# Layer with causal distance attention, causal softmax attention and gated feed-forwards

A Trainium2 kernel in raw Bass, and a series of changes to it. Each change is traced through the code, then its result is given.

The kernel runs eight sequences of 1024 tokens through a distance attention, a gated feed-forward, a sixteen-head causal softmax attention and a second feed-forward. Every engine builds its own queue with `schedule`, which steps a quarter counter `u`, emits `attention(u)` and then resumes each stage's generator whose next quarter has come. Stage matmuls share two PSUM banks, `side`, whose use `place` plans ahead, while the softmax attention rotates its scores through `max_bank` and `exp_bank` and accumulates in `o_bank`. Queries and keys are split into three bf16 parts, stored to `parts_dram` by `sp_proj3` and gathered by `sp_stack` into three rotating pairs `ks[r]` and `qs[r]`. All order between engines comes from explicit semaphores with running counts.

## The inputs

The reference program's inputs, by name, type and shape:

~~~text
L0_attn_a_x: float32 [8, 1024, 256]
L0_attn_a_wq: float32 [256, 256]
L0_attn_a_bq: float32 [256]
L0_attn_a_wk: float32 [256, 256]
L0_attn_a_bk: float32 [256]
L0_attn_a_wv: float32 [256, 256]
L0_attn_a_bv: float32 [256]
L0_attn_a_wo: float32 [256, 256]
L0_attn_a_bo: float32 [256]
L0_attn_a_w3d: float32 [3, 256]
L0_attn_a_b3d: float32 [3]
L0_attn_b_Wkqv: float32 [16, 256, 48]
L0_attn_b_bkqv: float32 [16, 48]
L0_ffn_W_r: float32 [256, 256]
L0_ffn_W_k: float32 [256, 256]
L0_ffn_W_v: float32 [256, 256]
L0_ffn_mu_r: float32 [256]
L0_ffn_mu_k: float32 [256]
~~~

## The kernel

This version passes the check below. Parts that the changes do not touch are left out, as marked.

~~~python
from contextlib import ExitStack
import concourse.bass as bass
from concourse import mybir
F32 = mybir.dt.float32
BF16 = mybir.dt.bfloat16
ALU = mybir.AluOpType
ACT = mybir.ActivationFunctionType
AX = mybir.AxisListType
P = 128
B, S, C = 8, 1024, 256
H, HD = 16, 16
NT = S // P
NC = C // P
HALF = S // 2
TPH = HALF // P
GH = 4
NG = H // GH
H8 = P // HD
NHT = H // H8
EPS = 1e-5
SCALE = HD ** -0.5
TINY = 1e-18
LOWEST = -3.0e38
VC = C + 4
POS, ONE = C, C + 3
VW = HD + 1
HI, MID, LO = 0, 1, 2
K_SLOTS = (HI, MID, LO, HI, MID, HI)
Q_SLOTS = (HI, HI, HI, MID, MID, LO)
KROWS = HD * len(K_SLOTS)
SROWS = KROWS + 2
MAX_BANKS, EXP_BANKS = 3, 2
STACKS = 3
N_STACK_DMA = 9
KEY_PIECES = [(kt, P * kt, HALF) for kt in range(TPH)] + \
             [(kt, max(HALF, P * kt), S) for kt in range(NT)]
DIAGONAL = [q0 == P * kt for kt, q0, _ in KEY_PIECES]
NTH_DIAGONAL = [sum(DIAGONAL[:m]) for m in range(len(KEY_PIECES))]
QUERY_PIECES = [(i, 0, P * (i + 1)) for i in range(TPH)] + \
               [(i, 0, HALF) for i in range(TPH, NT)] + \
               [(i, HALF, P * (i + 1)) for i in range(TPH, NT)]
NP = len(KEY_PIECES)
assert NP == len(QUERY_PIECES) == 12
NS = NG * NP
LEAD = NP + 2
PIECES = B * NS
SLOTS = PIECES + LEAD + 4
GROUPS = B * NG
X_BUFFERS = 3
XO = 16
QUARTERS = 4 * SLOTS
TURN = 4 * NS
ATT1, FFN2, FFN4, PROJ3 = -44, 50, 82, 114
FIRST = {("att1", 0): -220, ("ffn2", 0): -126, ("proj3", 0): -74,
         ("att1", 1): -28, ("ffn2", 1): 66, ("proj3", 1): 114}
OUTPUT_AT = [4 * (LEAD + TPH + 1) + 1, 4 * (LEAD + NP + 1) + 1]
LN_HALF = {"att1": 8, "ffn2": 16, "ffn4": 16, "proj3": 12}
STAGES = []
for n in range(B + 2):
    if n < B:
        STAGES += [(FIRST.get((s, n), TURN * (n - 1) + at), s, n, 0)
                   for s, at in (("att1", ATT1), ("ffn2", FFN2), ("proj3", PROJ3))]
    if 2 <= n <= B:
        STAGES += [(TURN * (n - 1) + FFN4, "ffn4", n - 2, 0)]
STAGES += [(start + LN_HALF[s], s, n, 1) for start, s, n, _ in STAGES]
STAGES += [(OUTPUT_AT[h] + 4 * NP * (GROUPS - 1) + 10, "ffn4", B - 1, h) for h in range(2)]
STAGES.sort()
LN_AT = {stage[1:]: q for q, stage in enumerate(STAGES)}
FFN_AT = {key: f for f, key in enumerate([stage[1:] for stage in STAGES if stage[1] in ("ffn2", "ffn4")])}
def halves_before(stage, n, h):
    return sum(1 for item in STAGES[:LN_AT[stage, n, h]] if item[1] in ("ffn2", "ffn4"))
PIECE_TIME = [2 + (q1 - q0) // P for _, q0, q1 in KEY_PIECES] + [5, 5, 5]
PIECE_AT = [34 + sum(PIECE_TIME[:p]) for p in range(NP + 4)]
def attended_from(t):
    return t + 2 if t < TPH else TPH + t + 2
JOBS = {"ln": [("tr", c, 12 + c, 1, 1, 2) for c in range(NC)],
        "att1": [("values1", t, 16 + t + TPH * (t // TPH), 1, 1, 2) for t in range(NT)] +
                [("positions", k, 29 + k, 1, 1, 1) for k in range(6)] +
                [("attend", t, PIECE_AT[attended_from(t)] + 2, t // 2 + 1, 1, 2) for t in range(NT)],
        "ffn": [("keys", j, 24 + 2 * j, 2, 1, 1) for j in range(2)] +
               [("receptance", j, 31 + 2 * j, 2, 1, 1) for j in range(2)] +
               [("products", j, 36 + 2 * j, 2, 1, 2) for j in range(2)],
        "proj3": [("project", j, 24 + 3 * j, 2, 1, 1) for j in range(8)] +
                 [("values3", j, 26 + 6 * j, 2, 3, 2) for j in range(4)]}
def stage_jobs(s, n, h):
    jobs = [((name, s, n, h, k), *when) for name, k, *when in JOBS["ln"]]
    body = "ffn" if s in ("ffn2", "ffn4") else s
    if body == "ffn" or h == 0:
        jobs += [((name, s, n, h, k), *when) for name, k, *when in JOBS[body]]
    return jobs
def place():
# ... lines 92 to 96 left out
    parts.sort(key=lambda part: part[0])
    rows = [(4 * NP * (g + 1) + 1, ("maxima", g)) for g in range(GROUPS)]
    rows += [(OUTPUT_AT[h] + 4 * NP * g + 5, ("output", g, h)) for g in range(GROUPS) for h in range(2)]
    rows.sort()
    quarters, bank, emptied, late = {}, {}, {}, []
    free, before, shift, u = [BEGIN, BEGIN], BEGIN, 0, BEGIN
    while parts or rows:
        while rows and rows[0][0] <= u and min(free) <= u:
            key = rows.pop(0)[1]
            k = free.index(min(free))
            quarters[key], bank[key], emptied[key] = [u], k, u + 2
            free[k] = u + 2
        if parts:
            at, key, k, last = parts[0]
            regained = max(0, shift - max(0, at - before) // 4)
            if at + regained <= u and (k > 0 or min(free) <= u):
                parts.pop(0)
                before, shift = at, max(regained, u - at)
                late.append((at, shift))
                if k == 0:
                    bank[key] = free.index(min(free))
# ... lines 118 to 122 left out
        u += 1
    return quarters, bank, emptied, late
NEVER = 10 ** 6
BEGIN = STAGES[0][0]
PARTS_AT, BANK, EMPTIED_AT, LATE = place()
BANK[0,], BANK[1,] = 0, 1
END = max(EMPTIED_AT.values()) + 20
WRITTEN_AT = {}
# ... lines 131 to 133 left out
def clock(start):
    return lambda k: WRITTEN_AT[start + k]
P1_AT = [sum(S - P * j for j in range(kt)) for kt in range(NT)]
P1_COLS = sum(S - P * j for j in range(NT))
def bass_hybrid(nc, x, wq, bq, wk, bk, wv, bv, wo, bo, w3d, b3d, wkqv, bkqv, w_r, w_k, w_v,
                mu_r, mu_k, out):
    parts_dram = nc.dram_tensor("parts_dram", [B, 2, NHT, 3, HD, H8, S], BF16, kind="Internal").ap()
    nc.disable_value_cache = True
    with ExitStack() as ctx:
        def sb(name, shape, dt=F32):
            return ctx.enter_context(nc.sbuf_tensor(name, shape, dt))
        def psum(name):
            return ctx.enter_context(nc.psum_tensor(name, [P, HALF], F32))
        def sem(name):
            return ctx.enter_context(nc.semaphore(name))
        side = [psum(f"side{k}") for k in range(2)]
        max_bank = [psum(f"max_bank{k}") for k in range(MAX_BANKS)]
        exp_bank = [psum(f"exp_bank{k}") for k in range(EXP_BANKS)]
        o_bank = psum("o_bank")
        ident = sb("ident", [P, P])
# ... lines 154 to 164 left out
        BV, MUR, MUK, BKQ = 0, 2, 4, 6
# ... lines 166 to 185 left out
        v3 = [sb(f"v3{k}", [P, NT, H, VW]) for k in range(2)]
        ks = [sb(f"ks{r}", [SROWS, GH, S], BF16) for r in range(STACKS)]
        qs = [sb(f"qs{r}", [SROWS, GH, S], BF16) for r in range(STACKS)]
        piece_max = sb("piece_max", [P, GH, NP])
        neg_max = sb("neg_max", [P, 2, GH, NT], BF16)
# ... lines 191 to 227 left out
        part_stored = [sem(f"part_stored{k}") for k in range(2)]
        stack_ready = [sem(f"stack_ready{r}") for r in range(STACKS)]
        max_full, max_free, c_step, negmax_ready, negmaxT_full, negmaxT_ready, crow_ready = (
            sem(n) for n in ("max_full", "max_free", "c_step", "negmax_ready", "negmaxT_full",
# ... lines 232 to 242 left out
        def dve_statistics(at, s, n, h):
# ... lines 244 to 246 left out
            for t in range(TPH):
# ... lines 248 to 255 left out
                elif t == 0:
                    dve.wait_ge(xb_added, 8 * n + 2 * (NG - 1) + h + 1)
                last = dve.bn_stats(st[:, r, t, :], src[:, TPH * h + t, :])
            last.then_inc(ln_step, 1)
# ... lines 260 to 281 left out
        def act_transposed(at, s, n, h):
            act, q = nc.scalar, LN_AT[s, n, h]
            for c in range(NC):
                yield EMPTIED_AT["tr", s, n, h, c]
                act.wait_ge(tr_full, 2 * q + c + 1)
                if c == 0:
                    if s == "att1":
                        act.wait_ge(v3_full, 4 * n)
                    else:
                        act.wait_ge(v1_full, 8 * (n + 1 if s == "ffn2" else min(n + 3, B)) if s != "proj3" else 0)
                    if halves_before(s, n, h):
                        act.wait_ge(xr_ready, halves_before(s, n, h))
# ... lines 294 to 296 left out
        def pe_transposed(s, n, h):
            q = LN_AT[s, n, h]
            for c in range(NC):
                yield PARTS_AT["tr", s, n, h, c][0]
                nc.tensor.wait_ge(xh_ready, TPH * (q + 1))
                bank = side_job(("tr", s, n, h, c), xt_ready, 2 * q + c + 1)
                for t in range(TPH):
                    mm = nc.tensor.transpose(bank[:, P * t:P * (t + 1)], xh[:, t, P * c:P * (c + 1)],
                                             ident[:, :])
                mm.then_inc(tr_full, 1)
        def dve_att1(at, n):
            dve = nc.vector
            def values(t):
                dve.wait_ge(v1_full, 8 * n + t + 1)
                dve.tensor_tensor(vp[:, t, 0:C + 3], side_of("values1", "att1", n, 0, t)[:, 0:C + 3], bias_vp[:, :],
                                  ALU.add).then_inc(vp_ready, 1)
            def negate(h):
                dve.wait_ge(vp_ready, 8 * n + TPH * (h + 1))
                if n > 0:
                    dve.wait_ge(p1_exp, NP * n)
                dve.tensor_scalar(neg_pos[:, TPH * h:TPH * (h + 1), :],
                                  vp[:, TPH * h:TPH * (h + 1), POS:POS + 3], -1.0, None,
                                  ALU.mult).then_inc(neg_ready, 1)
            def distance(p):
                kt, q0, q1 = KEY_PIECES[p]
                w = q1 - q0
                dve.wait_ge(sum_ready, NP * n + p + 1)
                dve.wait_ge(third_ready, NP * n + p + 1)
                dve.scalar_tensor_tensor(out=sq[:, p % 2, 0, 0:w], in0=sq[:, p % 2, 0, 0:w],
                                         scalar=TINY, in1=sq[:, p % 2, 2, 0:w],
                                         op0=ALU.max, op1=ALU.add).then_inc(dist2_ready, 1)
            def residual(t):
                bank = side_of("attend", "att1", n, 0, t)
                dve.wait_ge(pv1_full, 8 * n + t + 1)
                dve.reciprocal(rinv1[:, t:t + 1], bank[:, ONE:ONE + 1]).then_inc(rinv_done, 1)
                dve.wait_ge(rinv_done, 8 * n + t + 1)
                res = xs[n % X_BUFFERS][:, t, :]
                dve.scalar_tensor_tensor(out=res, in0=bank[:, 0:C], scalar=rinv1[:, t:t + 1], in1=res,
                                         op0=ALU.mult, op1=ALU.add).then_inc(x1_done, 1)
            for t in range(NT):
                yield EMPTIED_AT["values1", "att1", n, 0, t]
                values(t)
                if t % TPH == TPH - 1:
                    yield EMPTIED_AT["values1", "att1", n, 0, t] + 1
                    negate(t // TPH)
            for p in range(NP + 3):
                for t in range(NT):
                    if attended_from(t) == p:
                        yield EMPTIED_AT["attend", "att1", n, 0, t]
                        residual(t)
                if p < NP:
                    yield at(PIECE_AT[p + 1])
                    distance(p)
        def act_att1(at, n):
            act = nc.scalar
            def positions(c, h):
                k = 3 * h + c
                act.wait_ge(pb_full, 6 * n + k + 1)
                act.activation(pb[:, c, HALF * h:HALF * (h + 1)], side_of("positions", "att1", n, 0, k)[:, :],
                               ACT.Copy).then_inc(pb_ready, 1)
            def square(p, c):
                kt, q0, q1 = KEY_PIECES[p]
                w = q1 - q0
                if c == 0:
                    act.wait_ge(neg_ready, 2 * n + kt // TPH + 1)
                    act.wait_ge(pb_ready, 6 * n + (3 if q1 <= HALF else 6))
                    act.wait_ge(p1_exp, NP * n + max(0, p - 1))
                    if p == 0 and halves_before("att1", n, 0):
                        act.wait_ge(tm_ready, 2 * halves_before("att1", n, 0))
                mm = act.activation(sq[:, p % 2, c, 0:w], pb[:, c, q0:q1], ACT.Square,
# ... lines 367 to 371 left out
            def transform(p, k):
# ... lines 373 to 379 left out
                elif k == 1:
                    act.wait_ge(log_done, NP * n + p + 1)
                    act.activation(d, d, ACT.Exp, scale=0.5).then_inc(dist_done, 1)
                else:
                    if p == 0:
                        act.wait_ge(pv1_full, 8 * n)
                    act.wait_ge(dist_done, NP * n + p + 1)
                    act.activation(p1[:, at:at + w], d, ACT.Exp, scale=-SCALE).then_inc(p1_exp, 1)
            for k in range(6):
                yield EMPTIED_AT["positions", "att1", n, 0, k]
                positions(k % 3, k // 3)
            for p in range(NP + 1):
# ... lines 392 to 398 left out
        def pool_att1(at, n):
            pool = nc.gpsimd
            def select(p):
                kt, q0, _ = KEY_PIECES[p]
                block = p1[:, P1_AT[kt]:P1_AT[kt] + P]
                pool.wait_ge(p1_exp, NP * n + p + 1).then_inc(p1_seen, 1)
                pool.affine_select(out=block, in_=block, compare_op=ALU.is_ge, fill=0.0, base=0,
                                   pattern=[[1, P]], channel_multiplier=-1).then_inc(p1_sel, 1)
            for p in range(NP + 2):
                if p >= 2 and DIAGONAL[p - 2]:
                    yield at(PIECE_AT[p])
                    select(p - 2)
# ... lines 411 to 416 left out
        def pe_att1(n):
            pe = nc.tensor
            def values(t):
                if t % TPH == 0:
                    pe.wait_ge(xt_ready, 2 * LN_AT["att1", n, t // TPH] + 2)
                bank = side_job(("values1", "att1", n, 0, t), vp_ready, 8 * n + t + 1)
                for c in range(NC):
                    mm = pe.matmul(bank[:, 0:C + 3], xt[:, c, XO + P * t:XO + P * (t + 1)], wvp[:, c, :],
                                   start=(c == 0), stop=(c == NC - 1))
                mm.then_inc(v1_full, 1)
            def positions(c, h):
                pe.wait_ge(vp_ready, 8 * n + TPH * (h + 1))
                bank = side_job(("positions", "att1", n, 0, 3 * h + c), pb_ready, 6 * n + 3 * h + c + 1)
                for t in range(TPH):
                    mm = pe.transpose(bank[:, P * t:P * (t + 1)],
                                      vp[:, TPH * h + t, POS + c:POS + c + 1].to_broadcast([P, P]),
                                      ident[:, :])
                mm.then_inc(pb_full, 1)
# ... lines 435 to 440 left out
            for t in range(NT):
                yield PARTS_AT["attend", "att1", n, 0, t][0]
                m = t + 1 if t < TPH else TPH + t + 1
                pe.wait_ge(p1_exp, NP * n + m)
                pe.wait_ge(p1_sel, NT * n + t + 1)
# ... lines 446 to 476 left out
        def dve_ffn(at, s, n, h):
# ... lines 478 to 493 left out
                    in1=before[:, c, :], op0=ALU.mult, op1=ALU.add)
            last.then_inc(xr_ready, 1)
            for j in range(2):
                yield EMPTIED_AT["products", s, n, h, j]
                if f > 0:
                    dve.wait_ge(x_added, 2 * f - 1 + j)
                dve.wait_ge(th_ready, 2 * f + j + 1)
                dve.wait_ge(v_full, 2 * f + j + 1)
                dve.tensor_tensor(tm[:, 2 * j:2 * j + 2, :], th[:, 2 * j:2 * j + 2, :],
                                  side_of("products", s, n, h, j)[:, :].rearrange("p (t c) -> p t c", c=C),
                                  ALU.mult).then_inc(tm_ready, 1)
        def act_ffn(at, s, n, h):
            act, f = nc.scalar, FFN_AT[s, n, h]
            def relu_k(j):
                act.wait_ge(k_full, 2 * f + j + 1)
                if f > 0:
                    act.wait_ge(ka_ready, 2 * f - 1 + j)
                act.activation(kr[:, j, :], side_of("keys", s, n, h, j)[:, :], ACT.Relu).then_inc(kr_ready, 1)
            def sigmoid(j, k):
                job = 2 * f + j + 1
                r = th[:, 2 * j:2 * j + 2, :]
                if k == 0:
                    if f > 0:
                        act.wait_ge(tm_ready, 2 * f - 1 + j)
                    act.wait_ge(r_full, job)
                    act.activation(r, side_of("receptance", s, n, h, j)[:, :].rearrange("p (t c) -> p t c", c=C),
                                   ACT.Exp, scale=-1.0).then_inc(rexp_done, 1)
                elif k == 1:
                    act.wait_ge(rexp_done, job)
                    act.activation(r, r, ACT.Ln, bias=1.0).then_inc(rlog_done, 1)
                else:
                    act.wait_ge(rlog_done, job)
                    act.activation(r, r, ACT.Exp, scale=-1.0).then_inc(th_ready, 1)
            for j in range(2):
                yield EMPTIED_AT["keys", s, n, h, j]
                relu_k(j)
            for j, k, late in ((0, 0, 0), (0, 1, 1), (1, 0, 0), (0, 2, 3), (1, 1, 2), (1, 2, 4)):
                yield EMPTIED_AT["receptance", s, n, h, j] + late
                sigmoid(j, k)
        def pe_ffn(s, n, h):
            pe, f = nc.tensor, FFN_AT[s, n, h]
            for j in range(2):
                job = "keys", s, n, h, j
                yield PARTS_AT[job][0]
                pe.wait_ge(xk_ready, f + 1)
                bank = side_job(job, kr_ready, 2 * f + j + 1)
                for c in range(NC):
                    yield PARTS_AT[job][c]
                    mm = pe.matmul(bank[:, :], wkT[:, c, P * j:P * (j + 1)], xk[:, c, :],
                                   start=(c == 0), stop=(c == NC - 1))
                mm.then_inc(k_full, 1)
            for name, lhs, rhs, full, taken, ready, value in (
                    ("receptance", xr, wrT, r_full, rexp_done, xr_ready, f + 1),
                    ("products", ka, wvT, v_full, tm_ready, ka_ready, 2 * f + 2)):
                for j in range(2):
                    job = name, s, n, h, j
                    yield PARTS_AT[job][0]
                    pe.wait_ge(ready, value)
                    bank = side_job(job, taken, 2 * f + j + 1)
                    for t in range(2):
                        yield PARTS_AT[job][t]
                        for c in range(NC):
                            mm = pe.matmul(bank[:, C * t:C * (t + 1)],
                                           lhs[:, c, P * (2 * j + t):P * (2 * j + t + 1)], rhs[:, c, :],
                                           start=(c == 0), stop=(c == NC - 1))
                    mm.then_inc(full, 1)
        def dve_proj3(at, n):
            dve = nc.vector
            for j in range(8):
                r = j % 2
                yield at(24 + 3 * j + 3)
                dve.wait_ge(part_stored[r], 64 * n + 16 * (j // 2))
                dve.wait_ge(x32_ready, 8 * n + j + 1)
                dve.tensor_copy(parts[:, r, HI, :], x32[:, r, :]).then_inc(hi_done, 1)
                yield at(24 + 3 * j + 4)
                dve.wait_ge(hi_done, 8 * n + j + 1)
                dve.tensor_tensor(x32[:, r, :], x32[:, r, :], parts[:, r, HI, :],
                                  ALU.subtract).then_inc(rest_done, 1)
                yield at(24 + 3 * j + 5)
                dve.wait_ge(rest_done, 8 * n + j + 1)
                dve.tensor_copy(parts[:, r, MID, :], x32[:, r, :]).then_inc(mid_done, 1)
        def act_proj3(at, n):
            act = nc.scalar
            for j in range(8):
                yield EMPTIED_AT["project", "proj3", n, 0, j]
                kq, ht = (j // NHT) % 2, j % NHT
                act.wait_ge(kq_full, 8 * n + j + 1)
                act.wait_ge(lo_done, 8 * n + max(j - 1, 0))
                act.activation(x32[:, j % 2, :], side_of("project", "proj3", n, 0, j)[:, :], ACT.Identity,
                               bias=cols[:, BKQ + 2 * kq + ht:BKQ + 2 * kq + ht + 1]).then_inc(x32_ready, 1)
        def pool_proj3(at, n):
            for j in range(8):
                yield at(24 + 3 * j + 6)
                nc.gpsimd.wait_ge(mid_done, 8 * n + j + 1)
                nc.gpsimd.tensor_tensor(parts[:, j % 2, LO, :], x32[:, j % 2, :], parts[:, j % 2, MID, :],
                                        ALU.subtract).then_inc(lo_done, 1)
        def sp_proj3(at, n):
            for j in range(8):
                yield at(24 + 3 * j + 7)
                h, kq, ht = j // 4, (j // NHT) % 2, j % NHT
                nc.sync.wait_ge(lo_done, 8 * n + j + 1)
                nc.sync.dma_start(
                    parts_dram[n, kq, ht].rearrange("r d h n -> (d h) r n")[:, :, HALF * h:HALF * (h + 1)],
                    parts[:, j % 2, :, :]).then_inc(part_stored[j % 2], 16)
            for group in range(NG * n, NG * n + (1 if n else STACKS)):
                sp_stack(group)
        def pe_proj3(n):
            pe = nc.tensor
            for j in range(8):
                h, kq, ht = j // 4, (j // NHT) % 2, j % NHT
                job = "project", "proj3", n, 0, j
                yield PARTS_AT[job][0]
                pe.wait_ge(xt_ready, 2 * LN_AT["proj3", n, h] + 2)
                bank = side_job(job, x32_ready, 8 * n + j + 1)
                for c in range(NC):
                    yield PARTS_AT[job][c]
                    mm = pe.matmul(bank[:, :], wkq[:, c, kq, ht, :, :],
                                   xt[:, c, XO + HALF * h:XO + HALF * (h + 1)],
                                   start=(c == 0), stop=(c == NC - 1))
                mm.then_inc(kq_full, 1)
        def pe_values3(n):
            for j in range(4):
                job = "values3", "proj3", n, 0, j
                yield PARTS_AT[job][0]
                bank = side_job(job, v3_ready, 4 * n + j + 1)
                for t in range(2):
                    yield PARTS_AT[job][t]
                    at = P * (2 * j + t)
                    for c in range(NC):
                        mm = nc.tensor.matmul(bank[:, C * t:C * (t + 1)], xt[:, c, XO + at:XO + at + P],
                                              wv3[:, c, :, :], start=(c == 0), stop=(c == NC - 1))
                mm.then_inc(v3_full, 1)
        def dve_values3(at, n):
            for j in range(4):
                yield EMPTIED_AT["values3", "proj3", n, 0, j]
                if j == 0 and n >= 2:
                    nc.vector.wait_ge(pv_done, NS * (n - 1))
                nc.vector.wait_ge(v3_full, 4 * n + j + 1)
                for t in range(2):
                    last = nc.vector.tensor_tensor(
                        v3[n % 2][:, 2 * j + t, :, 0:HD],
                        side_of("values3", "proj3", n, 0, j)[:, C * t:C * (t + 1)].rearrange("p (h d) -> p h d", d=HD),
                        bv3[:, :, :], ALU.add)
                last.then_inc(v3_ready, 1)
        def sp_load(n, h):
            if n >= X_BUFFERS:
                nc.sync.wait_ge(out_stored[h], 16 * (n - X_BUFFERS + 1))
            nc.sync.dma_start(xs[n % X_BUFFERS][:, TPH * h:TPH * (h + 1), :],
                              x_tok[n][:, TPH * h:TPH * (h + 1), :]).then_inc(x_loaded[n % X_BUFFERS][h], 16)
        def sp_store(n, h):
            nc.sync.wait_ge(x_added, 2 * FFN_AT["ffn4", n, h] + 2)
            nc.sync.dma_start(out_tok[n][:, TPH * h:TPH * (h + 1), :],
                              xs[n % X_BUFFERS][:, TPH * h:TPH * (h + 1), :]).then_inc(out_stored[h], 16)
        def sp_stack(group):
            n, g = divmod(group, NG)
            r = group % STACKS
            ht, h0 = g // 2, GH * (g % 2)
            if group >= STACKS:
                nc.sync.wait_ge(s_full, GH * NP * (group - STACKS + 1))
            for k in range(2):
                nc.sync.wait_ge(part_stored[k], 64 * n + 64)
            src = parts_dram[n]
            def copy(to, kq, slot, part, count):
                nc.sync.dma_start(
                    to[HD * slot:HD * (slot + count), :, :],
                    src[kq, ht, part:part + count].rearrange("r d h n -> (r d) h n")[:, h0:h0 + GH, :]
                ).then_inc(stack_ready[r], 16)
            copy(ks[r], 0, 0, HI, 3)
            copy(ks[r], 0, 3, HI, 2)
            copy(ks[r], 0, 5, HI, 1)
            for slot, part in enumerate(Q_SLOTS):
                copy(qs[r], 1, slot, part, 1)
        emptied = [None, None]
        def side_of(*job):
            return side[BANK[job]]
        def side_job(job, taken, value):
            k = BANK[job]
            if emptied[k] is not None:
                nc.tensor.wait_ge(*emptied[k])
            emptied[k] = (taken, value)
            return side[k]
        def pe_att3(u):
            pe = nc.tensor
            t, j = divmod(u, GH)
            e = t - LEAD
            if 0 <= t < PIECES:
                g, m = divmod(t, NP)
                if m == 0 and j == 0:
                    pe.wait_ge(stack_ready[g % STACKS], 16 * N_STACK_DMA * (g // STACKS + 1))
                tile, k0, k1 = QUERY_PIECES[m]
                r = g % STACKS
                if u >= MAX_BANKS:
                    pe.wait_ge(max_free, u + 1 - MAX_BANKS)
                pe.matmul(max_bank[u % MAX_BANKS][:, 0:k1 - k0], qs[r][0:KROWS, j, P * tile:P * (tile + 1)],
                          ks[r][0:KROWS, j, k0:k1], start=True, stop=True).then_inc(max_full, 1)
            if 0 <= e < PIECES:
                g, m = divmod(e, NP)
                if m == 0 and j == 0:
                    pe.wait_ge(crow_ready, 32 * (g + 1))
                kt, q0, q1 = KEY_PIECES[m]
                r = g % STACKS
                k = GH * e + j
                if k >= EXP_BANKS:
                    pe.wait_ge(exp_done, k + 1 - EXP_BANKS)
                pe.matmul(exp_bank[k % EXP_BANKS][:, 0:q1 - q0], ks[r][:, j, P * kt:P * (kt + 1)],
                          qs[r][:, j, q0:q1], start=True, stop=True).then_inc(s_full, 1)
            if j == GH - 1 and 1 <= e <= PIECES:
                g, m = divmod(e - 1, NP)
                n = g // NG
                kt, q0, q1 = KEY_PIECES[m]
                h = 0 if m < TPH else 1
                if g % NG == 0 and m == 0:
                    pe.wait_ge(v3_ready, 4 * n + 4)
                pe.wait_ge(exp_done, GH * e)
# ... lines 708 to 711 left out
                for j in range(GH):
                    mm = pe.matmul(o_bank[32 * j:32 * j + VW, q0 - HALF * h:q1 - HALF * h],
                                   v3[n % 2][:, kt, GH * (g % NG) + j, :], pt[:, (e - 1) % 2, j, 0:q1 - q0],
                                   start=(kt == 0), stop=(q1 - q0 == P), skip_group_check=True)
                mm.then_inc(pv_done, 1)
        def act_att3(u):
            act = nc.scalar
            t, j = divmod(u, GH)
            e = t - LEAD
            if 0 <= e < PIECES:
                m = e % NP
                kt, q0, q1 = KEY_PIECES[m]
                if j == 0 and e > 1:
                    act.wait_ge(pv_done, e - 1)
                k = GH * e + j
                act.wait_ge(s_full, k + 1)
                act.activation(pt[:, e % 2, j, 0:q1 - q0], exp_bank[k % EXP_BANKS][:, 0:q1 - q0], ACT.Exp,
                               scale=SCALE).then_inc(exp_done, 1)
        def dve_att3(u):
            dve = nc.vector
            t, j = divmod(u, GH)
            if 0 <= t < PIECES:
                g, m = divmod(t, NP)
                tile, k0, k1 = QUERY_PIECES[m]
                w = k1 - k0
                if m == 0 and j == 0 and g > 0:
                    dve.wait_ge(negmax_ready, g)
                scores = max_bank[u % MAX_BANKS][:, 0:w]
                dve.wait_ge(max_full, u + 1).then_inc(scores_seen, 1)
                if k1 == P * (tile + 1):
                    dve.tensor_tensor_reduce(scores, scores, mask[:, HALF - w:HALF], 1.0, LOWEST, ALU.add, ALU.max,
                                             piece_max[:, j, m:m + 1]).then_inc(max_free, 1)
                else:
                    dve.tensor_reduce(piece_max[:, j, m:m + 1], scores, AX.X, ALU.max).then_inc(max_free, 1)
                if m == NP - 1 and j == GH - 1:
                    dve.wait_ge(max_free, u + 1)
                    dve.tensor_tensor(piece_max[:, :, TPH:NT], piece_max[:, :, TPH:NT],
                                      piece_max[:, :, NT:NP], ALU.max).then_inc(c_step, 1)
                    dve.wait_ge(c_step, 2 * g + 1)
                    dve.tensor_scalar(neg_max[:, 0, :, :], piece_max[:, :, 0:NT], -1.0, None,
                                      ALU.mult).then_inc(c_step, 1)
                    dve.wait_ge(c_step, 2 * g + 2)
                    dve.scalar_tensor_tensor(out=neg_max[:, 1, :, :], in0=piece_max[:, :, 0:NT],
                                             scalar=-1.0, in1=neg_max[:, 0, :, :], op0=ALU.mult,
                                             op1=ALU.subtract).then_inc(negmax_ready, 1)
        def pool_att3(u):
            pool = nc.gpsimd
            t, j = divmod(u, GH)
            e = t - LEAD - 1
            if j == 0 and 0 <= e < PIECES and DIAGONAL[e % NP]:
                block = pt[:, e % 2, :, 0:P]
                pool.wait_ge(exp_done, GH * (e + 1)).then_inc(exp_seen, 1)
                pool.affine_select(out=block, in_=block, compare_op=ALU.is_ge, fill=0.0, base=0,
                                   pattern=[[0, GH], [1, P]], channel_multiplier=-1).then_inc(sel_done, 1)
        def sp_att3(u):
            t, j = divmod(u, GH)
            g, early = divmod(t + 9, NP)
            if j == 0 and early == 0 and STACKS <= g < GROUPS and g % NG:
                sp_stack(g)
            n, late = divmod(t - NS, NS)
            if j == 0 and late == 35 and 0 <= n < B - 2:
                for h in range(2):
                    sp_store(n, h)
                for h in range(2):
                    if n + X_BUFFERS < B:
                        sp_load(n + X_BUFFERS, h)
        def pe_maxima(g):
            yield PARTS_AT["maxima", g][0]
            nc.tensor.wait_ge(negmax_ready, g + 1)
            bank = side_job(("maxima", g), negmaxT_ready, g + 1)[:, :].bitcast(BF16)
            for c in range(2):
                mm = nc.tensor.transpose(bank[0:GH * NT, P * c:P * (c + 1)],
                                         neg_max[:, c, :, :].rearrange("p j t -> p (j t)"), identb[:, :])
            mm.then_inc(negmaxT_full, 1)
        def dve_maxima(g):
            yield EMPTIED_AT["maxima", g]
            nc.vector.wait_ge(negmaxT_full, g + 1)
            if g > 0:
                nc.vector.wait_ge(crow_ready, 32 * g)
            bank = side_of("maxima", g)[:, :].bitcast(BF16)
            nc.vector.tensor_copy(neg_maxT[:, :, :],
                                  bank[0:GH * NT, 0:2 * P].rearrange("p (c n) -> p c n", c=2)
                                  ).then_inc(negmaxT_ready, 1)
        def sp_maxima(g):
            yield EMPTIED_AT["maxima", g] + 1
            r = g % STACKS
            nc.sync.wait_ge(negmaxT_ready, g + 1)
            for c in range(2):
                nc.sync.dma_start(qs[r][KROWS + c:KROWS + c + 1, :, :], neg_maxT[:, c, :]
                                  ).then_inc(crow_ready, 16)
        def act_output(g, h):
            yield OUTPUT_AT[h] + 4 * NP * g
            nc.scalar.wait_ge(pv_done, NP * g + (TPH if h == 0 else NP))
            if 2 * g + h > 1:
                nc.scalar.wait_ge(on_full, 2 * g + h - 1)
            nc.scalar.activation(ot[:, h, :], o_bank[:, :], ACT.Copy).then_inc(ot_ready, 1)
        def pe_output(g, h):
            yield PARTS_AT["output", g, h][0]
            nc.tensor.wait_ge(ot_ready, 2 * g + h + 1)
            bank = side_job(("output", g, h), on_ready, 2 * g + h + 1)
            for q in range(TPH):
                mm = nc.tensor.transpose(bank[:, P * q:P * (q + 1)], ot[:, h, P * q:P * (q + 1)], ident[:, :])
            mm.then_inc(on_full, 1)
        def dve_output(g, h):
            yield EMPTIED_AT["output", g, h]
            dve, k = nc.vector, 2 * g + h
            dve.wait_ge(on_full, k + 1)
# ... lines 819 to 828 left out
        def pool_output(g, h):
            yield EMPTIED_AT["output", g, h] + 2
            n, c0 = g // NG, GH * HD * (g % NG)
            nc.gpsimd.wait_ge(on_ready, 2 * g + h + 1)
            nc.gpsimd.wait_ge(x_added, 2 * FFN_AT["ffn2", n, h] + 2)
            x_half = xs[n % X_BUFFERS][:, TPH * h:TPH * (h + 1), c0:c0 + GH * HD]
            nc.gpsimd.tensor_tensor(x_half, x_half, on[:, :, :, :].rearrange("p t j d -> p t (j d)"),
                                    ALU.add).then_inc(xb_added, 1)
        def schedule(attention, maxima, output, stage):
            parts = [maxima(g) for g in range(GROUPS) if maxima]
            parts += [output(g, h) for g in range(GROUPS) for h in range(2) if output]
            parts += [part for start, s, n, h in STAGES for part in stage(clock(start), s, n, h)]
            parts = [[next(part), part] for part in parts]
            for u in range(BEGIN, END):
                attention(u)
                for entry in parts:
                    while entry[0] <= u:
                        entry[0] = next(entry[1], NEVER)
                parts = [entry for entry in parts if entry[0] < NEVER]
            assert not parts
        block = ctx.enter_context(nc.Block())
        @block.sync
        def _(sp):
# ... lines 852 to 866 left out
            for n in range(X_BUFFERS):
                for h in range(2):
                    sp_load(n, h)
            schedule(sp_att3, sp_maxima, None, lambda at, s, n, h: [sp_proj3(at, n)] if s == "proj3" and h == 0 else [])
            for n in range(B - 2, B):
                for h in range(2):
# ... lines 873 to 876 left out
        def _(pool):
# ... lines 878 to 891 left out
            pool.wait_ge(consts_ready, 8)
            for r in range(STACKS):
                pool.memset(ks[r][KROWS:SROWS, :, :], 1.0).then_inc(rows_of_ones, 1)
            def stage(at, s, n, h):
                body = {"att1": [pool_att1(at, n)], "proj3": [pool_proj3(at, n)]}.get(s, []) if h == 0 else []
                return [pool_normalise(at, s, n, h)] + ([pool_ffn(at, s, n, h)] if s in ("ffn2", "ffn4") else body)
            pool.wait_ge(rows_of_ones, STACKS)
            pool.wait_ge(weights_ready, 1)
            schedule(pool_att3, None, pool_output, stage)
        @block.scalar
        def _(act):
            def stage(at, s, n, h):
                body = {"att1": [act_att1(at, n)], "proj3": [act_proj3(at, n)]}.get(s, []) if h == 0 else []
                return [act_transposed(at, s, n, h)] + ([act_ffn(at, s, n, h)] if s in ("ffn2", "ffn4") else body)
            act.preload_act_table_set("natural_log_exp_and_others")
            act.wait_ge(weights_ready, 1)
            schedule(act_att3, None, act_output, stage)
        @block.vector
        def _(dve):
# ... lines 911 to 954 left out
            def stage(at, s, n, h):
                body = {"att1": [dve_att1(at, n)], "proj3": [dve_proj3(at, n), dve_values3(at, n)]}.get(s, []) if h == 0 else []
                return [dve_statistics(at, s, n, h)] + ([dve_ffn(at, s, n, h)] if s in ("ffn2", "ffn4") else body)
            schedule(dve_att3, dve_maxima, dve_output, stage)
        @block.tensor
        def _(pe):
# ... lines 961 to 965 left out
            def setup_job():
                jobs[0] += 1
                return side_job(((jobs[0] - 1) % 2,), setup_taken, jobs[0])
# ... lines 969 to 996 left out
            pe.wait_ge(consts_ready, 8)
            pe.wait_ge(rows_of_ones, STACKS)
            def stage(at, s, n, h):
                body = {"att1": [pe_att1(n)], "proj3": [pe_proj3(n), pe_values3(n)]}.get(s, []) if h == 0 else []
                return [pe_transposed(s, n, h)] + ([pe_ffn(s, n, h)] if s in ("ffn2", "ffn4") else body)
            schedule(pe_att3, pe_maxima, pe_output, stage)
_INS = ['L0_attn_a_x', 'L0_attn_a_wq', 'L0_attn_a_bq', 'L0_attn_a_wk', 'L0_attn_a_bk', 'L0_attn_a_wv',
# ... lines 1004 to 1006 left out
_OUTS = [((B, S, C), 'float32')]
def kernel(**inputs):
# ... lines 1009 to 1014 left out
    for name in _INS:
        a = _np.ascontiguousarray(inputs[name])
        arrays[f"in_{name}_dram"] = a
        args.append(nc.dram_tensor(f"in_{name}_dram", a.shape, _mybir.dt.from_np(a.dtype), kind="ExternalInput").ap())
    for i, (shape, dtype) in enumerate(_OUTS):
        dt = _mybir.dt.from_np(_np.dtype(dtype))
        args.append(nc.dram_tensor(f"out_{i}_dram", shape, dt, kind="ExternalOutput").ap())
# ... lines 1022 to 1025 left out
~~~

## The check

Each version is built for the chip and then run in the instruction-level simulator with its race detector on. The run must end, and the outputs must be finite and agree with the reference within bounds. A version can fail by a data race (a PSUM bank conflict among them), a semaphore race, a deadlock, NaN or inf, wrong values, a read of memory that it has not written, or a refusal by the build. The simulator fills memory that was never written with NaN and refuses most reads of bytes that still belong to an earlier tile.

## Change 1, to the kernel above

This one passes the check and is taken as given; some later changes start from it.

~~~diff
--- before.py
+++ after.py
@@ -595,8 +595,6 @@
                 nc.sync.dma_start(
                     parts_dram[n, kq, ht].rearrange("r d h n -> (d h) r n")[:, :, HALF * h:HALF * (h + 1)],
                     parts[:, j % 2, :, :]).then_inc(part_stored[j % 2], 16)
-            for group in range(NG * n, NG * n + (1 if n else STACKS)):
-                sp_stack(group)
         def pe_proj3(n):
             pe = nc.tensor
             for j in range(8):
@@ -765,9 +763,11 @@
                                    pattern=[[0, GH], [1, P]], channel_multiplier=-1).then_inc(sel_done, 1)
         def sp_att3(u):
             t, j = divmod(u, GH)
-            g, early = divmod(t + 9, NP)
-            if j == 0 and early == 0 and STACKS <= g < GROUPS and g % NG:
-                sp_stack(g)
+            if u == -4:
+                for g in range(STACKS):
+                    sp_stack(g)
+            if j == 0 and (t + 4) % NP == 0 and STACKS <= (t + 4) // NP < GROUPS:
+                sp_stack((t + 4) // NP)
             n, late = divmod(t - NS, NS)
             if j == 0 and late == 35 and 0 <= n < B - 2:
                 for h in range(2):
~~~

## Change 2, to the kernel above

~~~diff
--- before.py
+++ after.py
@@ -29,7 +29,7 @@
 Q_SLOTS = (HI, HI, HI, MID, MID, LO)
 KROWS = HD * len(K_SLOTS)
 SROWS = KROWS + 2
-MAX_BANKS, EXP_BANKS = 3, 2
+MAX_BANKS, EXP_BANKS = 2, 2
 STACKS = 3
 N_STACK_DMA = 9
 KEY_PIECES = [(kt, P * kt, HALF) for kt in range(TPH)] + \
~~~

The change reduces the PSUM banks that rotate under the score matmuls of `pe_att3` from three to two. Two things are to be checked: whether nothing queued on DVE ahead of `dve_att3(u - 2)` depends on PE work queued behind `pe_att3(u)`'s `max_free` wait, and whether that wait's count proves the reduction of `max_bank[u % MAX_BANKS]` finished before the bank is rewritten.

`pe_att3(u)` now waits for `max_free` to reach u + 1 - 2 = u - 1. `schedule` emits `attention(u)` first and the parts of quarter u after it, so the parts ahead of `dve_att3(u - 2)` on DVE belong to quarters up to u - 3. DVE bodies that read a side bank, such as `dve_values3` and `dve_maxima`, yield `EMPTIED_AT`; PE fills that bank at `PARTS_AT`, an earlier quarter and so ahead of `pe_att3(u)`. `dve_proj3`, which reaches PE through ACT's `x32_ready`, keeps the same order: `JOBS` places job j's matmuls from 24 + 3 * j, and the `HI` copy has the offset 24 + 3 * j + 3. `dve_att3(u - 2)` itself needs `max_full` at u - 1, which `pe_att3(u - 2)` supplies, and its `c_step` and `negmax_ready` waits are met by earlier DVE instructions. The new edge closes no circle.

Either branch of `dve_att3` adds exactly one to `max_free`, on the instruction that reads `scores`. VectorE's queue is strict FIFO, as the PSUM page of the Trainium skill states, so u - 1 increments mean that scores 0 to u - 2 are reduced. Bank u % 2 last held score u - 2, so its reduction has finished; score u - 1 lies in the other bank.

Verdict: it passes the check.

Result: the version passed the check.

## Change 3, on top of change 1

~~~diff
--- before.py
+++ after.py
@@ -595,6 +595,8 @@
                 nc.sync.dma_start(
                     parts_dram[n, kq, ht].rearrange("r d h n -> (d h) r n")[:, :, HALF * h:HALF * (h + 1)],
                     parts[:, j % 2, :, :]).then_inc(part_stored[j % 2], 16)
+            for group in range(NG * n, NG * n + (1 if n else STACKS)):
+                sp_stack(group)
         def pe_proj3(n):
             pe = nc.tensor
             for j in range(8):
~~~

The change puts the loop of `sp_stack` calls back at the end of `sp_proj3` while the calls in `sp_att3` stay. Two things are to be checked: whether `stack_ready[r]` reaching `16 * N_STACK_DMA * (g // STACKS + 1)` proves that group `g`'s own copies have landed, and whether every copy into `ks[r]` and `qs[r]` is ordered against other copies and matmul reads of the same rows.

One `sp_stack` call issues nine copies, three into `ks[r]` and six into `qs[r]`, each adding 16 to `stack_ready[r]`: 144 a call. For group 0 `pe_att3` waits for 16 * 9 * 1 = 144. Groups 0, 1 and 2 are now issued by `sp_proj3(0)` and also under `if u == -4:`, so 288 is headed for `stack_ready[0]`, and 144 can be a mixture of both sets. Group 3's threshold is 288 as well, so the duplicates alone let its matmuls read group 0's rows. That fault would harm a chip.

The second place breaks sooner, when group 0's second set is issued. Both sets contain `copy(ks[r], 0, 0, HI, 3)`, which writes partitions 0 to 47 of `ks[0]`. For group 0 `if group >= STACKS:` is false, and the `part_stored` waits for 64 are already met, so `sp_stack` holds nothing back.

Both copies sit on SP's queue, but the DMA page of the Trainium skill says that a shared queue does not order two DMAs' writes. Though the bytes are identical, these are unordered writes to the same rows of `ks[0]`: a data race.

Verdict: it fails with a data race.

Result: the version failed with a data race.

~~~text
RaceCondition: Single-core race (core 0)
WRITE(ks0) without proper synchronization with prior op WRITE(ks0) that updates stack_ready0 to 16, but this WRITE only waited on stack_ready0 >= 0. Both are SDMA packets (numbered per (queue, engine) ring, over the whole run, in the order their producers registered them): prior is packets on HWDGE queue of SP (qSPDynamicHW) engines 0,1,2,3,4,5,6,7,8,9,10,11,12,13,14,15 (#29 on engine 0); current is packets on HWDGE queue of SP (qSPDynamicHW) engines 0,1,2,3,4,5,6,7,8,9,10,11,12,13,14,15 (#56 on engine 0): same ring (engine 0), but no packet from #29 up to (not including) #56 carries DMB or WB [cut]
[cut]
~~~

## Change 4, on top of change 1

~~~diff
--- before.py
+++ after.py
@@ -565,11 +565,11 @@
                 dve.wait_ge(part_stored[r], 64 * n + 16 * (j // 2))
                 dve.wait_ge(x32_ready, 8 * n + j + 1)
                 dve.tensor_copy(parts[:, r, HI, :], x32[:, r, :]).then_inc(hi_done, 1)
-                yield at(24 + 3 * j + 4)
+                yield at(16 + 3 * j + 4)
                 dve.wait_ge(hi_done, 8 * n + j + 1)
                 dve.tensor_tensor(x32[:, r, :], x32[:, r, :], parts[:, r, HI, :],
                                   ALU.subtract).then_inc(rest_done, 1)
-                yield at(24 + 3 * j + 5)
+                yield at(16 + 3 * j + 5)
                 dve.wait_ge(rest_done, 8 * n + j + 1)
                 dve.tensor_copy(parts[:, r, MID, :], x32[:, r, :]).then_inc(mid_done, 1)
         def act_proj3(at, n):
~~~

The change gives the subtraction and the `MID` copy in `dve_proj3` clock offsets eight quarters earlier, leaving the `HI` copy's offset alone. Two things are to be checked: whether the three steps keep their order in DVE's queue, with `hi_done` and `rest_done` covering each read after write, and whether DVE's waits at the new positions depend on nothing queued behind them.

`dve_proj3` is one generator, so its three steps enter DVE's queue in text order whatever quarter each yields. For job j the offsets are now 27 + 3j, 20 + 3j and 21 + 3j. After the `HI` copy the next two quarters have already passed, and `while entry[0] <= u:` takes both steps at once. The subtraction waits for `hi_done` at 8n + j + 1, the number of job j's own `HI` copy, which covers its read of `parts[:, r, HI, :]` and its overwrite of `x32`. The `MID` copy waits likewise on `rest_done` before reading `x32`. The `MID` slot's old readers belong to the previous job on slot r: its store is counted by `part_stored[r]` at 64n + 16 * (j // 2), awaited before the `HI` copy, and that store had awaited Pool's `lo_done`.

At the moved positions DVE waits only for `hi_done` and `rest_done`, both incremented by the instruction just in front. The `HI` copy keeps its quarter and its waits. Its `x32_ready` rests on ACT's `lo_done` wait at 8n + max(j - 1, 0), hence on the `MID` copy of an earlier job, ahead of it in DVE's queue. No circle closes.

Verdict: it passes the check.

Result: the version passed the check.
